# A change to a kernel

A Trainium2 kernel in raw Bass. Each change is traced through the code before it is run; then its result is given, and at the end why.

## The inputs

From the reference program:

~~~python
kernel_name = 'mk_hybrid_d1_jaxref_r8_591ad9'
~~~

The reference program's inputs, by name, type and shape:

~~~text
L0_attn_a_hidden_states: float32 [8, 512, 128]
L0_attn_a_ln_weight: float32 [128]
L0_attn_a_ln_bias: float32 [128]
L0_attn_a_k_weight: float32 [512, 128]
L0_attn_a_q_weight: float32 [512, 128]
L0_attn_a_bias: float32 [128]
L0_attn_b_w_qkv: float32 [384, 128]
L0_attn_b_w_out: float32 [128, 128]
L0_ffn_gate_w: float32 [128, 8]
L0_ffn_gate_b: float32 [8]
L0_ffn_w1: float32 [8, 128, 512]
L0_ffn_b1: float32 [8, 512]
L0_ffn_w2: float32 [8, 512, 128]
L0_ffn_b2: float32 [8, 128]
L0_ffn_ws1: float32 [128, 512]
L0_ffn_bs1: float32 [512]
L0_ffn_ws2: float32 [512, 128]
L0_ffn_bs2: float32 [128]
~~~

## The kernel

This version passes the check below. Parts that the changes do not touch are left out, as marked.

~~~python
from contextlib import ExitStack
import numpy as np
import concourse.bass as bass
from concourse import mybir
ALU = mybir.AluOpType
ACT = mybir.ActivationFunctionType
F32 = mybir.dt.float32
F16 = mybir.dt.float16
BF16 = mybir.dt.bfloat16
U32 = mybir.dt.uint32
I32 = mybir.dt.int32
AX = mybir.AxisListType
RMAX = bass.bass_isa.ReduceOp.max
P = 128
LN_EPS = 1e-5
HEADS, HEAD_DIM = 16, 8
E = 8
TPG = 4
GT = TPG * P
HB = 4
X_SCALE = 1024.0
ROW = 2 * P + 4
AT_DEST, AT_GATE = 2 * P, 2 * P + 2
HALF_PI = float(np.pi / 2)
CLIP = float(np.float32(1.0 - 1e-6))
ROOT_MAX = float(1.0 / np.sqrt(1.0 - CLIP * CLIP))
GUARD = float((1e-12 * np.pi ** 9) ** 2)
# ... lines 28 to 33 stand in the diff
    engine.wait_ge(semaphore, value)
def settle(engine, passed):
    engine.sem_inc(passed, 1)
def steps(engine, count, unroll, parts, table=None):
    most = max(lag for lag, _ in parts)
    first = unroll * (1 + -(-max(0, most - 1) // unroll)) if unroll > 2 else 2 * -(-(most + 1) // 2)
    loops = max(0, (count - first) // unroll)
    def straight(s):
        for lag, part in parts:
            u = s - lag
            if 0 <= u < count:
                part(u, u // unroll, u % unroll, *(table(u, 1) if table else ()))
    if loops < 2:
        for s in range(count + most):
            straight(s)
        return
    for s in range(first):
        straight(s)
    with engine.Fori(0, loops) as i:
        known = {}
        for k in range(unroll):
            for lag, part in parts:
                c = (k - lag) % unroll
                h = i + (first + k - lag - c) // unroll
                if table and k - lag not in known:
                    known[k - lag] = table(i * unroll + (first + k - lag), 1)[0]
                part(h * unroll + c, h, c, *([known[k - lag]] if table else ()))
    for s in range(first + loops * unroll, count + most):
        straight(s)
def build(nc, x_in, ln_w, ln_b, k_w, q_w, a_bias, w_qkv, w_out, gate_w, gate_b,
          w1, b1, w2, b2, ws1, bs1, ws2, bs2, out):
    B, S, D = x_in.shape
    NG = B * S // GT
    NT = NG * TPG
    TOK = NT * P
    assert D == P and S == GT
    REGION = TOK + RU
    UNITS = (2 * TOK + E * (RU - 1)) // RU
    UNITS = -(-UNITS // 4) * 4
    SPARE = UNITS - 2 * TOK // RU
    HT = NT // 2
    PADS = E + SPARE
    NA = 2 * NG
    EARLY = 4
    WE = (E + 1) * HB * P
    routed = nc.dram_tensor("routed_rows", [E * REGION + SPARE * RU, ROW // 2], I32).ap()
    results = nc.dram_tensor("expert_results", [2 * TOK + PADS * RU, D], F32).ap()
    ctx = ExitStack()
    with ctx:
        def sb(name, shape, dt=F32):
            return ctx.enter_context(nc.sbuf_tensor(name, shape, dt))
        def sem(name):
            return ctx.enter_context(nc.semaphore(name))
        X = sb("X", [P, NT, D])
# ... lines 88 to 91 left out
        def carve(shape):
            n = int(np.prod(shape))
            ap = big[:, carved[0]:carved[0] + n]
            carved[0] += n
            names = "abcd"[:len(shape)]
            sizes = dict(zip(names, shape))
            return ap.rearrange(f"p ({' '.join(names)}) -> p {' '.join(names)}", **sizes)
# ... lines 99 to 113 left out
        onesb, before = sb("onesb", [P, P], BF16), sb("before", [P, P], BF16)
# ... lines 115 to 123 left out
        S1, S2, SG, SH = (scl[:, i:i + 1] for i in range(4))
        INV1, INV2, INVG, SB = (scl[:, i:i + 1] for i in range(4, 8))
# ... lines 126 to 136 left out
        SC, RR = sb("SC", [P, 4, 1024]), sb("RR", [P, 4, 1024])
# ... lines 138 to 141 left out
        HF = SC
# ... lines 143 to 147 left out
        HH = carve([2 * HB * GT // 2]).bitcast(F16).rearrange("p (r b t) -> p r b t", r=2, b=HB)
        HL = carve([2 * HB * GT // 2]).bitcast(F16).rearrange("p (r b t) -> p r b t", r=2, b=HB)
        HHF, HLF = HH.rearrange("p r b t -> p r (b t)"), HL.rearrange("p r b t -> p r (b t)")
        CBS, CT = carve([2, TPG, E + 1]), carve([2, TPG, P])[0:E + 1]
        SLQ = sb("SLQ", [P, 4, TPG, 2], U32)
# ... lines 153 to 155 left out
        IXF, SLF = sb("IXF", [P, NT, 2]), sb("SLF", [P, NT, 2])
# ... lines 157 to 161 left out
        UE, UR, UM = sb("UE", [P, UNITS]), sb("UR", [P, UNITS]), sb("UM", [P, UNITS])
        URI = sb("URI", [P, UNITS], I32)
        UW, UB = sb("UW", [P, UNITS], I32), sb("UB", [P, UNITS], I32)
        routing_at = carved[0]
        LG, MX = carve([NT, E]), carve([NT, 8])
        IX = carve([NT, 8]).bitcast(U32)
        OH, CB2, EX, PLACE = carve([2, HT, E]), carve([2, HT, E]), carve([E, HT]), carve([HT, E])
# ... lines 169 to 179 stand in the diff
        QF, KF = carve([2, GT]), carve([2, TPG, D])
        QP, KP = carve([2, GT]), carve([2, TPG, D])
        QM, KM = YSQ, RN
        VF = carve([2, TPG, D + 1])
        KVM = carve([2, D + HEADS])
        NRM, RNR = carve([2, TPG, HEADS]), carve([2, TPG, HEADS])
        OB2 = carve([2, TPG, D])
        OT = carve([2, GT])
        assert carved[0] <= NA * 1024, carved[0]
# ... lines 189 to 199 stand in the diff
                ("value", (0, 0), (0, 0), (per, per))]
        for layer in range(2):
            if layer:
                USES.append(("linear", (3 * per, 3 * per), (2 * per, 2 * per), (2 * per, 2 * per)))
            for half in "ab":
# ... lines 205 to 211 stand in the diff
        def used(ring, part, slot):
            n = 0
            for name, *rings in USES:
                if name == part:
                    return n
                n += rings["ABC".index(ring)][slot]
            raise ValueError(part)
        def read(ring, part, slot, n):
            return used(ring, part, slot) + n + 1
        names = """x_loaded kw_loaded small_loaded w1_loaded w2_loaded consts_made
# ... lines 222 to 225 left out
            s_ready u_ready r_ready
            at_ready sq_ready p3_ready s6_ready p9_ready o_ready ss_ready rx_ready
            xh_ready xl_ready xt_ready gate_ready route_step pm_ready counts_ready places_ready
            gap_ready th_ready routed_out_ready rows_ready
# ... lines 230 to 239 stand in the diff
        ROUTE_STEPS = 2 * HT + 14
# ... lines 241 to 251 stand in the diff
            at = (n + NA - CHUNKS + 1) % NA
            return big[:, at * 1024:(at + 1) * 1024]
        def weight_part(c):
            return slice(c % (CHUNKS // 2) * 2 * WE // CHUNKS, (c % (CHUNKS // 2) + 1) * 2 * WE // CHUNKS)
# ... lines 256 to 258 left out
        def table_values(engine_type, table, stride):
            def values(u, n):
                _, found = nc.values_load_multi_w_load_instructions(
                    table[0:1, bass.ds(u, n)], [engine_type], min_val=0, max_val=(E - 1) * stride,
# ... lines 263 to 267 left out
        def _(sp):
            grouped = X[:].rearrange("p (g t) d -> p g t d", t=TPG)
            for half in range(2):
                mine = slice(half * NG // 2, (half + 1) * NG // 2)
                sp.dma_start(grouped[:, mine, :, :], x_view[:, mine, :, :]).then_inc(s["x_loaded"], 16)
            sp.dma_start(KW[:], k_w.rearrange("(b p) d -> p b d", p=P)).then_inc(s["kw_loaded"], 16)
# ... lines 274 to 280 left out
            for dst, src in small:
                sp.dma_start(dst, src).then_inc(s["small_loaded"], 16)
# ... lines 283 to 285 left out
            sp.dma_start(w1_stage[:, E * HB * P:WE], ws1).then_inc(s["w1_loaded"], 16)
            sp.dma_start(w2_stage[:, 0:E * HB * P].rearrange("p (e h d) -> p e h d", e=E, h=HB),
                         w2.rearrange("e (h p) d -> p e h d", p=P)).then_inc(s["w2_loaded"], 16)
            sp.dma_start(w2_stage[:, E * HB * P:WE].rearrange("p (h d) -> p h d", h=HB),
                         ws2.rearrange("(h p) d -> p h d", p=P)).then_inc(s["w2_loaded"], 16)
            for layer in range(2):
                sp.wait_ge(s["table_ready"], layer + 1)
                sp.wait_ge(s["pads_made"], 2)
                for e in range(E):
                    row = sp.value_load(PADI[0:1, e:e + 1], min_val=0, max_val=E * REGION - RU)
                    sp.dma_start(routed[bass.ds(row, RU), :].rearrange("(r p) n -> p r n", p=P),
                                 pad_rows[:, e, :, :].bitcast(I32)).then_inc(s["pads_stored"], 16)
                if layer == 0:
                    for t in range(SPARE):
                        r0 = E * REGION + t * RU
                        sp.dma_start(routed[r0:r0 + RU, :].rearrange("(r p) n -> p r n", p=P),
                                     pad_rows[:, E + t, :, :].bitcast(I32)).then_inc(s["pads_stored"], 16)
                sp.wait_ge(s["pads_stored"], 16 * (E * (layer + 1) + SPARE))
# ... lines 304 to 311 stand in the diff
                    sp.dma_start_transpose(XT2[:, k, :, :], unit[:, 0:2 * P]).then_inc(xt_turned[k], 16)
# ... lines 313 to 321 stand in the diff
                                 results_view[:, bass.ds(g, 1), :]).then_inc(yg_loaded[k], 16)
                steps(sp, NG, 4, [(0, load_results)])
            def store(g, h, k):
                sp.wait_ge(s["x_moe"], NG + 1 + g)
                sp.dma_start(out_view[:, bass.ds(g, 1), :, :],
                             grouped[:, bass.ds(g, 1), :, :]).then_inc(s["stored"], 16)
            steps(sp, NG, 2, [(0, store)])
            sp.wait_ge(s["stored"], 16 * NG)
        @block.gpsimd
        def _(pool):
            made = [0]
            def const(ins):
                made[0] += 1
                ins.then_inc(s["consts_made"], 1)
# ... lines 336 to 368 left out
            pool.wait_ge(s["k_squares"], HB)
            pool.tensor_scalar(kss[:], kss[:], 1e-24, None, ALU.max).then_inc(s["k_prepared"], 1)
            pool.wait_ge(s["k_prepared"], 1)
            power(krs[:], kss[:], HB).then_inc(s["k_rs"], 1)
# ... lines 373 to 386 left out
            def x_scale(n, h, k):
# ... lines 388 to 391 left out
                wait(pool, c_read[slot], used("C", "value", slot) + h)
# ... lines 393 to 401 left out
            pool.iota(pad_rows[:, :, :, AT_DEST:AT_GATE].bitcast(I32),
                      pattern=[[RU, PADS], [P, RS_TILES], [0, 1]], base=2 * TOK,
                      channel_multiplier=1).then_inc(s["pads_made"], 1)
            for layer in range(2):
                if layer:
                    pool.wait_ge(s["x_moe"], 1)
                    pool.memset(VF[:, :, :, D:D + 1], 1.0).then_inc(s["ones_made"], 1)
                def scatter(g, h, slot):
                    pool.wait_ge(s["rows_ready"], 4 * (layer * NG + g + 1))
                    settle(pool, s["pool_passed"])
                    for t in range(TPG):
                        for c in range(2):
                            pool.indirect_dma_start(
                                routed, bass.IndirectOffsetOnAxis(ap=SLQ[:, slot, t, c:c + 1], axis=0),
                                XHL[:, slot, t, c, :].bitcast(I32), None).then_inc(scattered[slot], 16)
# ... lines 417 to 430 stand in the diff
                act.wait_ge(s["var_ready"], n)
                act.activation(EST[:], VA[:], ACT.Abs_reciprocal_sqrt).then_inc(s["root_ready"], 1)
            act.wait_ge(s["kw_loaded"], 16)
            for b in range(HB):
                act.activation(junk[:, b, :], KW[:, b, :], ACT.Square,
                               accum_out=kss[:, b:b + 1]).then_inc(s["k_squares"], 1)
            def query_affine(g, h, k):
# ... lines 438 to 440 left out
                act.activation(YSQ[:, k, :], PBk[k][:], ACT.Square, scale=LNW[:],
                               bias=LNB[:]).then_inc(s["ysq_a"], 1)
                act.activation(QT[:, bass.ds(g * GT, GT)], PBk[k][:], ACT.Identity, scale=LNW[:],
                               bias=LNB[:]).then_inc(b_read[k], 1)
            def query_norm(g, h, k):
                act.wait_ge(s["norm_a"], g + 1)
                wait(act, s["qt_a"], g - 1)
                act.activation(RN[:, k, :], PC[k][:], ACT.Abs_reciprocal_sqrt,
                               bias=tiny[:]).then_inc(c_read[k], 1)
# ... lines 450 to 453 left out
            def score_square(n, h, k):
# ... lines 455 to 457 left out
                act.activation(SC[:, k, :], PA[k % 2][:], ACT.Square).then_inc(s["u_ready"], 1)
# ... lines 459 to 465 left out
            def angle(n, h, k):
                wait(act, s["p9_ready"], n - 3)
                act.activation(RR[:, k, :], z_slot(n), ACT.Arctan).then_inc(s["at_ready"], 1)
            def angle_square(n, h, k):
                act.wait_ge(s["at_ready"], n + 1)
                act.activation(SC[:, k, :], RR[:, k, :], ACT.Square, bias=halfpi[:]).then_inc(s["sq_ready"], 1)
            def sixth(n, h, k):
                act.wait_ge(s["p3_ready"], n + 1)
                act.activation(SC[:, k, :], RR[:, k, :], ACT.Square).then_inc(s["s6_ready"], 1)
# ... lines 475 to 484 left out
            act.wait_ge(s["k_squares"], HB)
# ... lines 486 to 492 left out
            for layer in range(2):
                if layer:
                    root(roots(2))
                    def lin_exp(g, h, k):
# ... lines 497 to 503 left out
                        act.activation(VF[:, k, :, 0:D], kv[:, :, D:2 * D], ACT.Copy).then_inc(a_read[k], 1)
                        act.wait_ge(s["l_q_ready"], g + 1)
                        wait(act, s["l_qf"], g - 1)
                        act.activation(QM[:, k, :], PC[k][:], ACT.Exp).then_inc(s["l_qe"], 1)
                        act.activation(QP[:, k, :], PC[k][:], ACT.Relu).then_inc(c_read[k], 1)
                    def lin_turn_out(g, h, k):
                        act.wait_ge(s["l_ot"], g + 1)
                        wait(act, s["l_fin"], g - 1)
                        act.activation(OT[:, k, :], PA[k][:, 0:GT], ACT.Copy).then_inc(a_read[k], 1)
                    def lin_turn_x(g, h, k):
                        act.wait_ge(s["l_xt"], g + 1)
                        wait(act, s["l_q_ready"], g - 1)
                        act.activation(XTF[:, k, :], PBk[k][:], ACT.Copy).then_inc(b_read[k], 1)
# ... lines 517 to 523 left out
                def turn(g, h, k, half):
                    n = layer * NG + g
                    act.wait_ge(s["xt_ready"], n + 1)
                    act.activation(XT[:, bass.ds(g, 1), :, :].rearrange("p a c t -> p (a c t)"),
                                   PBk[k][:].bitcast(F16), ACT.Copy).then_inc(b_read[k], 1)
                def shared_gelu(n, h, k, early=False):
# ... lines 530 to 534 left out
                    for b in range(2):
                        col = E * HB + 2 * (k % 2) + b
                        ins = act.activation(HF[:, k, b * GT:(b + 1) * GT], PA[k % 2][:, b * GT:(b + 1) * GT],
                                             ACT.Gelu, scale=INV1, bias=B1T[:, col:col + 1])
                    ins.then_inc(a_read[k % 2], 1)
                root(roots(1 + 2 * layer))
                wait(act, s["hl_ready"], layer * NA)
                wait(act, s["rhl_ready"], layer * UNITS)
# ... lines 543 to 554 left out
                def gates_slot(n, h, k):
# ... lines 556 to 559 left out
                    act.activation(CBS[:, slot, :, :], CB[:, bass.ds(g * TPG, TPG), :],
                                   ACT.Copy).then_inc(s["cbs_ready"], 1)
                def turn_gates(n, h, k):
# ... lines 563 to 567 left out
                    act.activation(CT[:, slot, :, :].rearrange("p t c -> p (t c)"),
                                   PBk[slot][0:E + 1, :], ACT.Copy).then_inc(b_read[slot], 1)
                act.wait_ge(s["routed_out_ready"], 2 * (layer + 1))
                steps(act, NA, 4, [(0, gates_slot), (0, shared_gelu), (1, turn_gates)])
# ... lines 572 to 586 stand in the diff
            pe.wait_ge(s["consts_made"], CONSTS)
            pe.wait_ge(s["k_normed"], HB)
            for b in range(HB):
                last = pe.transpose(PBk[0][:, b * P:(b + 1) * P], KW[:, b, :], ident[:])
            last.then_inc(s["setup_t"], 1)
            pe.wait_ge(s["small_loaded"], 16 * 12)
            for b in range(3):
                pe.transpose(PBk[1][:, b * P:(b + 1) * P], WQKV[:, b, :], ident[:])
            pe.transpose(PBk[1][:, 3 * P:4 * P], WO[:], ident[:]).then_inc(s["setup_t"], 1)
            nb = (E + 1) * HB
            pe.transpose(PC[0][:, 0:nb], B1R[:], ident[0:nb, 0:nb]).then_inc(s["setup_t"], 1)
            def query_turn(g, h, k):
                pe.wait_ge(s["xn_done"], TPG * (g + 1))
                wait(pe, b_read[k], used("B", "query", k) + h)
                for t in range(TPG):
                    last = pe.transpose(PBk[k][:, t * P:(t + 1) * P], XN[:, k, t, :], ident[:])
                last.then_inc(s["yt_a"], 1)
            def query_sum(g, h, k):
                pe.wait_ge(s["ysq_a"], g + 1)
                wait(pe, c_read[k], used("C", "query", k) + h)
                pe.matmul(PC[k][:], onesf[:], YSQ[:, k, :]).then_inc(s["norm_a"], 1)
            steps(pe, NG, 2, [(1, query_sum), (0, query_turn)])
            def score(n, h, k):
                wait(pe, s["qt_a"], 2 * h + k // 2 + 1)
                wait(pe, a_read[k % 2], used("A", "score", k % 2) + 2 * h + k // 2)
# ... lines 612 to 619 left out
            def value(n, h, k):
# ... lines 621 to 624 left out
                wait(pe, c_read[slot], used("C", "value", slot) + h)
# ... lines 626 to 631 left out
            for layer in range(2):
                if layer:
                    part = "linear"
                    def lin_kv(g, h, k):
                        pe.wait_ge(b_read[k], read("B", part, k, 2 * h))
                        wait(pe, a_read[k], used("A", part, k) + 3 * h)
# ... lines 638 to 641 left out
                    def lin_q(g, h, k):
                        wait(pe, c_read[k], used("C", part, k) + 2 * h)
                        pe.matmul(PC[k][:], WQKVT[:, 0:D], XTF[:, k, :]).then_inc(s["l_q_ready"], 1)
                    def lin_state(g, h, k):
                        pe.wait_ge(s["l_kf"], g + 1)
                        pe.wait_ge(a_read[k], read("A", part, k, 3 * h))
                        wait(pe, b_read[k], used("B", part, k) + 2 * h + 1)
# ... lines 649 to 652 left out
                    def lin_out(g, h, k):
                        pe.wait_ge(b_read[k], read("B", part, k, 2 * h + 1))
                        pe.wait_ge(s["l_qf"], g + 1)
                        wait(pe, a_read[k], used("A", part, k) + 3 * h + 1)
# ... lines 657 to 660 left out
                    def lin_turn_out(g, h, k):
                        pe.wait_ge(a_read[k], read("A", part, k, 3 * h + 1))
# ... lines 663 to 665 left out
                    def lin_turn_x(g, h, k):
                        pe.wait_ge(s["xn_done"], 2 * NT + TPG * (g + 1))
                        wait(pe, b_read[k], used("B", part, k) + 2 * h)
# ... lines 669 to 671 left out
                    def lin_project(g, h, k):
                        pe.wait_ge(a_read[k], read("A", part, k, 3 * h + 2))
                        wait(pe, c_read[k], used("C", part, k) + 2 * h + 1)
# ... lines 675 to 680 left out
                def turn(g, h, k, half):
                    gp, n = f"gate{layer}{half}", layer * NG + g
                    pe.wait_ge(s["xl_ready"], n + 1)
                    wait(pe, b_read[k], used("B", gp, k) + h)
# ... lines 685 to 692 left out
                def gate(g, h, k, half):
                    gp = f"gate{layer}{half}"
                    pe.wait_ge(b_read[k], read("B", gp, k, h))
                    wait(pe, c_read[k], used("C", gp, k) + h)
# ... lines 697 to 702 left out
                sp_ = f"shared{layer}"
                def shared_up(n, h, k, early=False):
# ... lines 705 to 707 left out
                    wait(pe, a_read[k % 2], used("A", sp_, k % 2) + 2 * h + k // 2)
# ... lines 709 to 720 left out
                for half in range(2):
# ... lines 722 to 726 left out
                    for ring, weights, done in ((0, onesb, "counts_ready"), (1, before, "places_ready")):
                        wait(pe, c_read[ring], used("C", f"route{layer}{'ab'[half]}", ring))
                        pe.matmul(PC[ring][:, 0:HT * E], weights[:], pm).then_inc(s[done], 1)
                def gate_turn(n, h, k):
# ... lines 731 to 734 left out
                    wait(pe, b_read[slot], used("B", sp_, slot) + h)
# ... lines 736 to 738 left out
                def shared_down(n, h, k):
# ... lines 740 to 743 left out
                    wait(pe, c_read[slot], used("C", sp_, slot) + h)
                    pe.wait_ge(b_read[slot], read("B", sp_, slot, h))
                    for t in range(TPG):
                        o = PC[slot][:, t * D:(t + 1) * D]
                        for b in range(HB):
                            c = (E * HB + b) * P
                            hh, hl = HH[:, slot, b, t * P:(t + 1) * P], HL[:, slot, b, t * P:(t + 1) * P]
                            pe.matmul(o, hh, W2H[:, c:c + P], start=(b == 0), stop=False)
                            pe.matmul(o, hh, W2L[:, c:c + P], start=False, stop=False)
                            pe.matmul(o, hl, W2H[:, c:c + P], start=False, stop=False)
# ... lines 754 to 767 stand in the diff
                    last.then_inc(s["rh_ready"], 1)
# ... lines 769 to 788 stand in the diff
            xg = lambda g: bass.ds(g * TPG, TPG)
            def tile_rows(t):
                return X[:, bass.ds(t, 1), :].rearrange("p a d -> p (a d)")
            def bn(norm, g):
                for t in range(TPG):
                    dve.bn_stats(BN[:, bass.ds(g * TPG + t, 1), :].rearrange("p a n -> p (a n)"),
                                 tile_rows(g * TPG + t)).then_inc(s["bn_done"], 1)
            stat_steps = [0]
            def statistics(norm):
                dve.wait_ge(s["bn_done"], NT * (norm + 1))
                wait(dve, s["xn_done"], NT * norm)
                def step(ins):
                    stat_steps[0] += 1
                    ins.then_inc(s["stat_step"], 1)
# ... lines 803 to 837 left out
            def query(g, h, k):
                dve.wait_ge(c_read[k], read("C", "query", k, h))
# ... lines 840 to 847 left out
            dve.tensor_copy(KT[:], PBk[0][:]).then_inc(b_read[0], 1)
            dve.wait_ge(s["setup_t"], 2)
            dve.tensor_copy(WOT[:], PBk[1][:, 3 * P:4 * P]).then_inc(s["wot_copied"], 1)
            dve.tensor_copy(WQKVT[:], PBk[1][:, 0:3 * P]).then_inc(b_read[1], 1)
            dve.wait_ge(s["setup_t"], 3)
            dve.tensor_copy(B1T[:], PC[0][:, 0:(E + 1) * HB]).then_inc(c_read[0], 1)
# ... lines 854 to 869 left out
            dve.wait_ge(c_read[0], 1)
# ... lines 871 to 874 left out
            def scale(ins):
                made[0] += 1
                ins.then_inc(s["scales_made"], 1)
# ... lines 878 to 901 left out
            def tangent(n, h, k):
# ... lines 903 to 905 left out
                dve.scalar_tensor_tensor(z_slot(n), SC[:, k, :], ROOT_MAX, PA[k % 2][:], ALU.min,
                                         ALU.mult).then_inc(a_read[k % 2], 1)
# ... lines 908 to 917 left out
            def ninth(n, h, k):
# ... lines 919 to 921 left out
                dve.tensor_tensor(PB[:, slot, 2 * (k % 2):2 * (k % 2) + 2, :].rearrange("p b t -> p (b t)"),
                                  RR[:, k, :], SC[:, k, :], ALU.mult).then_inc(s["p9_ready"], 1)
            def add_values(n, h, k):
# ... lines 925 to 929 left out
                for t in range(TPG):
                    row = X[:, bass.ds(g * TPG + t, 1), :].rearrange("p a d -> p (a d)")
                    last = dve.scalar_tensor_tensor(row, PC[slot][:, t * D:(t + 1) * D],
                                                    RX[:, slot, t:t + 1], row, ALU.mult, ALU.add)
                last.then_inc(c_read[slot], 1)
                dve.wait_ge(c_read[slot], read("C", "value", slot, h))
                settle(dve, s["dve_passed"])
                bn(1, g)
# ... lines 938 to 944 stand in the diff
                        dve.wait_ge(c_read[k], read("C", "linear", k, 2 * h + 1))
                        settle(dve, s["dve_passed"])
                        bn(3, g)
                    def lin_normalise(g, h, k):
# ... lines 949 to 951 left out
                    def lin_elu(g, h, k):
# ... lines 953 to 957 left out
                        dve.wait_ge(c_read[k], read("C", "linear", k, 2 * h))
# ... lines 959 to 961 left out
                    def lin_mask(g, h, k):
# ... lines 963 to 966 left out
                        dve.tensor_scalar(KVM[:, k, D:D + HEADS], mask[:, D:D + HEADS],
                                          PBk[k][:, D:D + 1], None, ALU.mult).then_inc(b_read[k], 1)
                    def lin_divide(g, h, k):
# ... lines 970 to 977 left out
                        dve.tensor_tensor(OB2[:, k, :, :].rearrange("p t (n e) -> p t n e", n=HEADS),
                                          o[:, :, 0:D].rearrange("p t (n e) -> p t n e", n=HEADS),
                                          RNR[:, k, :, :].unsqueeze(3).to_broadcast([P, TPG, HEADS, HEAD_DIM]),
                                          ALU.mult).then_inc(a_read[k], 1)
                    def lin_add(g, h, k):
                        dve.wait_ge(s["l_fin"], g + 1)
                        dve.tensor_tensor(X[:, xg(g), :], PC[k][:].rearrange("p (t d) -> p t d", t=TPG),
                                          X[:, xg(g), :], ALU.add).then_inc(c_read[k], 1)
# ... lines 986 to 999 left out
                def logits(g, h, k, half):
                    n = layer * NG + g
                    dve.wait_ge(s["gate_ready"], n + 1)
                    dve.scalar_tensor_tensor(
                        LG[:, xg(g), :], PC[k][:, 0:TPG * E].rearrange("p (t e) -> p t e", t=TPG), INVG,
                        GB[:].unsqueeze(1).to_broadcast([P, TPG, E]), ALU.mult, ALU.add).then_inc(c_read[k], 1)
                def routing(half):
# ... lines 1007 to 1010 left out
                    def step(*several):
                        for ins in several:
                            n[0] += 1
                            ins.then_inc(s["route_step"], 1)
# ... lines 1015 to 1017 left out
                    for k in range(2):
                        dve.wait_ge(c_read[k], read("C", f"gate{layer}{letter}", k, per // 2 - 1))
# ... lines 1020 to 1039 left out
                    dve.tensor_tensor(PADF[:], EX[:, :, HT - 1], tiles[:, :, HT - 1],
                                      ALU.add).then_inc(c_read[0], 1)
                    dve.wait_ge(s["places_ready"], done)
                    dve.tensor_tensor(PLACE, PC[1][:, 0:HT * E].rearrange("p (t e) -> p t e", t=HT),
                                      EX.rearrange("p e t -> p t e"), ALU.add).then_inc(c_read[1], 1)
                    for k in range(2):
                        dve.wait_ge(c_read[k], read("C", rt, k, 0))
                    step(*[dve.tensor_tensor(SLT[:, c, :, :], PLACE, OH[:, c, :, :], ALU.mult)
                           for c in range(2)])
                    for c in range(2):
                        ins = dve.tensor_reduce(SLF[:, mine, c], SLT[:, c, :, :], AX.X, ALU.add)
                        if c == 0:
                            step(ins)
                    ins.then_inc(s["routed_out_ready"], 1)
                    assert n[0] == done * ROUTE_STEPS, n[0]
                    dve.wait_ge(s["routed_out_ready"], done)
                def rows(g):
# ... lines 1057 to 1066 left out
                def shared_split(n, h, k):
                    m, slot = layer * NA + n, k // 2
                    dve.wait_ge(a_read[k % 2], read("A", sp_, k % 2, 2 * h + k // 2))
# ... lines 1070 to 1073 left out
                    dve.tensor_scalar(HH[:, slot, b, :], hf, SH, None, ALU.mult).then_inc(s["hh_ready"], 1)
# ... lines 1075 to 1077 left out
                def shared_add(n, h, k):
# ... lines 1079 to 1082 left out
                    dve.scalar_tensor_tensor(X[:, xg(g), :], PC[slot][:].rearrange("p (t d) -> p t d", t=TPG),
                                             INV2, X[:, xg(g), :], ALU.mult, ALU.add).then_inc(c_read[slot], 1)
                def table():
                    n = [layer * TABLE_STEPS]
                    def step(ins):
                        n[0] += 1
                        ins.then_inc(s["table_step"], 1)
                        dve.wait_ge(s["table_step"], n[0])
                    one = slice(0, 1)
                    step(dve.tensor_tensor(CN[one], PADF[one], region_of[one], ALU.subtract))
# ... lines 1093 to 1100 stand in the diff
                    step(dve.tensor_tensor_scan(CUM[one], onesf[one, 0:E], NTF[one], 0.0, ALU.mult, ALU.add))
                    step(dve.tensor_scalar(JUMP[one], NTF[one], float(-RU), float(REGION), ALU.mult, ALU.add))
                    step(dve.memset(UE[one], 0.0))
                    step(dve.tensor_scalar(UR[one], unit_no[one], float(RU), None, ALU.mult))
# ... lines 1105 to 1110 left out
                    step(dve.tensor_scalar(UW[one], UE[one], float(E - 1), float(HB * P), ALU.min, ALU.mult))
                    step(dve.tensor_scalar(UB[one], UE[one], float(E - 1), float(HB), ALU.min, ALU.mult))
                    assert n[0] == (layer + 1) * TABLE_STEPS
                    dve.tensor_copy(URI[one], UR[one]).then_inc(s["table_ready"], 1)
                def later_rows(n, h, k):
                    if isinstance(n, int) and n in rows_at:
                        rows(rows_at[n])
# ... lines 1118 to 1122 left out
                steps(dve, NG // 2, 2, of_half(0, *gates))
                routing(0)
                rows(0)
                rows(1)
                steps(dve, NG // 2, 2, of_half(1, *gates))
                rows(2)
                rows(3)
                routing(1)
                rows(4)
# ... lines 1132 to 1163 stand in the diff
                    dve.wait_ge(c_read[k % 2], read("C", sp_, k % 2, 2 * h + k // 2))
                    x = X[:, xg(g), :]
                    y = YG[:, k, :].rearrange("p (t c d) -> p t c d", t=TPG, c=2)
                    dve.tensor_tensor(x, y[:, :, 0, :], x, ALU.add).then_inc(s["x_moe1"], 1)
                    dve.wait_ge(s["x_moe1"], n + 1)
                    dve.tensor_tensor(x, y[:, :, 1, :], x, ALU.add).then_inc(s["x_moe"], 1)
                if layer:
                    steps(dve, NG, 4, [(0, combine)])
                else:
                    def bn_combined(g, h, k):
                        dve.wait_ge(s["x_moe"], g + 1)
                        settle(dve, s["dve_passed"])
                        bn(2, g)
                    steps(dve, NG, 4, [(0, combine), (1, bn_combined)])
# ... lines 1178 to 1197 left out
~~~

## The check

Each version is built for the chip and then run in the instruction-level simulator with its race detector on. The run must end, and the outputs must be finite and agree with the reference within bounds. A version can fail by a data race, a semaphore race, a deadlock, NaN or inf, wrong values, a read of memory that it has not written, or a refusal by the build. The simulator fills memory that was never written with NaN and refuses most reads of bytes that still belong to an earlier tile.

## Change 1, to the kernel above

~~~diff
--- before.py
+++ after.py
@@ -28,6 +28,7 @@
 CHUNKS = 8
 RS_TILES = 2
 RU = RS_TILES * P
+RING = 6
 def wait(engine, semaphore, value):
     if isinstance(value, int) and value <= 0:
         return
@@ -169,11 +170,13 @@
         SLT = CB2
         assert carved[0] <= NA * 1024, carved[0]
         carved[0] = routing_at
-        XT2 = carve([4 * RU]).bitcast(F16).rearrange("p (u c t) -> p u c t", u=4, c=2)
-        TAIL = carve([4 * RS_TILES * (ROW - 2 * P) // 2]).bitcast(F16).rearrange("p (u r n) -> p u r n", u=4,
-                                                                                r=RS_TILES)
-        YT = carve([4, RS_TILES, D])
-        DG = sb("DG", [P, 4, RS_TILES, 2], U32)
+        XT2 = carve([RING * RU]).bitcast(F16).rearrange("p (u c t) -> p u c t", u=RING, c=2)
+        TAIL = carve([RING * RS_TILES * (ROW - 2 * P) // 2]).bitcast(F16).rearrange("p (u r n) -> p u r n", u=RING,
+                                                                                   r=RS_TILES)
+        YT = RR[:].rearrange("p k n -> p (k n)")[:, 0:RING * RU].rearrange("p (u r d) -> p u r d", u=RING, r=RS_TILES)
+        HH3 = HHF.rearrange("p r n -> p (r n)")[:, 0:3 * HB * RU].rearrange("p (u n) -> p u n", u=3)
+        HL3 = HLF.rearrange("p r n -> p (r n)")[:, 0:3 * HB * RU].rearrange("p (u n) -> p u n", u=3)
+        DG = sb("DG", [P, RING, RS_TILES, 2], U32)
         YG = RR
         assert carved[0] <= NA * 1024, carved[0]
         carved[0] = parts_at
@@ -189,11 +192,16 @@
         PA = [ctx.enter_context(nc.psum_tensor(f"PA{i}", [P, 1024], F32)) for i in range(2)]
         PBk = [ctx.enter_context(nc.psum_tensor(f"PB{i}", [P, 512], F32)) for i in range(2)]
         PC = [ctx.enter_context(nc.psum_tensor(f"PC{i}", [P, 512], F32)) for i in range(2)]
+        def up_out(k, b):
+            if k % 3 == 2:
+                return PBk[b // 2][:, b % 2 * RU:(b % 2 + 1) * RU]
+            return PA[k % 3][:, b * RU:(b + 1) * RU]
+        def down_out(k):
+            return PC[k % 2][:, 0:RU]
         a_read = [sem(f"a_read{i}") for i in range(2)]
         b_read = [sem(f"b_read{i}") for i in range(2)]
         c_read = [sem(f"c_read{i}") for i in range(2)]
         per = NG // 2
-        half_units = UNITS // 2
         USES = [("setup", (0, 0), (1, 1), (1, 0)),
                 ("query", (0, 0), (per, per), (per, per)),
                 ("score", (NA // 2, NA // 2), (0, 0), (0, 0)),
@@ -205,7 +213,9 @@
                 USES += [(f"gate{layer}{half}", (0, 0), (per // 2,) * 2, (per // 2,) * 2),
                          (f"route{layer}{half}", (0, 0), (0, 0), (1, 1))]
             USES += [(f"shared{layer}", (NA // 2, NA // 2), (per, per), (per, per)),
-                     (f"routed{layer}", (half_units,) * 2, (0, 0), (half_units,) * 2)]
+                     (f"routed{layer}", (0, 0), (0, 0), (0, 0))]
+        def turns(layer, k):
+            return layer * (-(-(UNITS - k) // RING))
         def of_half(half, *parts):
             g0 = NG // 2 * half
             return [(lag, lambda g, h, k, part=part: part(g0 + g, h, k, "ab"[half])) for lag, part in parts]
@@ -230,10 +240,11 @@
             cbs_ready cbt_ready scattered0 scattered1 scattered2 scattered3
             h1_ready hh_ready hl_ready y_ready
             table_step table_ready pads_made pads_stored
-            xt_turned0 xt_turned1 xt_turned2 xt_turned3 tail_loaded0 tail_loaded1 tail_loaded2
-            tail_loaded3 rh_ready rhh_ready
-            rhl_ready ro_ready dst_ready result_stored0 result_stored1 result_stored2
-            result_stored3 yg_loaded0 yg_loaded1 yg_loaded2 yg_loaded3 x_moe1 x_moe
+            xt_turned0 xt_turned1 xt_turned2 xt_turned3 xt_turned4 xt_turned5
+            tail_loaded0 tail_loaded1 tail_loaded2 tail_loaded3 tail_loaded4 tail_loaded5
+            rh_ready gelu_done rhh_ready rhl_ready ro_ready dst_ready out_done
+            result_stored0 result_stored1 result_stored2 result_stored3 result_stored4 result_stored5
+            yg_loaded0 yg_loaded1 yg_loaded2 yg_loaded3 x_moe1 x_moe
             l_xt l_q_ready l_kv_ready l_qe l_ke l_qf l_kf l_vf
             l_state l_kvm l_out l_nrm l_rnr l_ot l_fin ones_made stored""".split()
         s = {n: sem(n) for n in names}
@@ -241,11 +252,11 @@
         CONSTS, SCALE_STEPS, TABLE_STEPS = 23, 10, 35
         def roots(norm):
             return norm + 2
-        xt_turned = [s[f"xt_turned{i}"] for i in range(4)]
-        tail_loaded = [s[f"tail_loaded{i}"] for i in range(4)]
+        xt_turned = [s[f"xt_turned{i}"] for i in range(RING)]
+        tail_loaded = [s[f"tail_loaded{i}"] for i in range(RING)]
         yg_loaded = [s[f"yg_loaded{i}"] for i in range(4)]
         scattered = [s[f"scattered{i}"] for i in range(4)]
-        result_stored = [s[f"result_stored{i}"] for i in range(4)]
+        result_stored = [s[f"result_stored{i}"] for i in range(RING)]
         def angles_done(engine, n, h, k):
             engine.wait_ge(a_read[k % 2], read("A", "score", k % 2, 2 * h + k // 2))
         def z_slot(n):
@@ -304,8 +315,8 @@
                 for k in range(4):
                     sp.wait_ge(scattered[k], 16 * 2 * TPG * (NG // 4) * (layer + 1))
                 def load_rows(u, h, k):
-                    wait(sp, s["rh_ready"], layer * UNITS + u - 3)
-                    wait(sp, s["dst_ready"], layer * UNITS + u - 3)
+                    wait(sp, s["rh_ready"], layer * UNITS + u - RING + 1)
+                    wait(sp, s["dst_ready"], layer * UNITS + u - RING + 1)
                     row = sp.value_load(URI[0:1, bass.ds(u, 1)], min_val=0,
                                         max_val=E * REGION + (SPARE - 1) * RU)
                     unit = routed[bass.ds(row, RU), :].bitcast(F16)
@@ -313,9 +324,9 @@
                     sp.dma_start(TAIL[:, k, :, :].bitcast(I32),
                                  routed[bass.ds(row, RU), P:ROW // 2].rearrange(
                                      "(r p) n -> p r n", p=P)).then_inc(tail_loaded[k], 16)
-                steps(sp, UNITS, 4, [(0, load_rows)])
-                for k in range(4):
-                    sp.wait_ge(result_stored[k], 16 * RS_TILES * (UNITS // 4) * (layer + 1))
+                steps(sp, UNITS, RING, [(0, load_rows)])
+                for k in range(RING):
+                    sp.wait_ge(result_stored[k], 16 * RS_TILES * turns(layer + 1, k))
                 def load_results(g, h, k):
                     wait(sp, s["x_moe"], layer * NG + g - 3)
                     sp.dma_start(YG[:, bass.ds(k, 1), :],
@@ -417,14 +428,13 @@
                 steps(pool, NG, 4, [(0, scatter)])
                 def store_results(u, h, k):
                     n = layer * UNITS + u
-                    pool.wait_ge(c_read[k % 2], read("C", f"routed{layer}", k % 2, 2 * h + k // 2))
-                    pool.wait_ge(s["dst_ready"], n + 1)
+                    pool.wait_ge(s["out_done"], n + 1)
                     settle(pool, s["pool_passed"])
                     for r in range(RS_TILES):
                         pool.indirect_dma_start(
                             results, bass.IndirectOffsetOnAxis(ap=DG[:, k, r, 0:1], axis=0),
                             YT[:, k, r, :], None).then_inc(result_stored[k], 16)
-                steps(pool, UNITS, 4, [(0, store_results)])
+                steps(pool, UNITS, RING, [(0, store_results)])
         @block.scalar
         def _(act):
             def root(n):
@@ -572,15 +582,15 @@
                 def routed_gelu(u, h, k, b1_at):
                     m = layer * UNITS + u
                     act.wait_ge(s["rh_ready"], m + 1)
-                    wait(act, s["rhl_ready"], m - 3)
+                    wait(act, s["rhl_ready"], m - 2)
                     settle(act, s["act_passed"])
                     for b in range(HB):
-                        ins = act.activation(HF[:, k, b * RU:(b + 1) * RU], PA[k % 2][:, b * RU:(b + 1) * RU],
+                        ins = act.activation(HF[:, k % 3, b * RU:(b + 1) * RU], up_out(k, b),
                                              ACT.Gelu, scale=INV1, bias=B1T[:, bass.ds(b1_at + b, 1)])
-                    ins.then_inc(a_read[k % 2], 1)
+                    ins.then_inc(s["gelu_done"], 1)
                 act.wait_ge(s["table_ready"], layer + 1)
                 act.wait_ge(s["hl_ready"], (layer + 1) * NA)
-                steps(act, UNITS, 4, [(0, routed_gelu)],
+                steps(act, UNITS, RING, [(0, routed_gelu)],
                       table_values(mybir.EngineType.Activation, UB, HB))
         @block.tensor
         def _(pe):
@@ -754,14 +764,14 @@
                         last = pe.matmul(o, CT[:, slot, t, :], B2A[:], start=False, stop=True)
                     last.then_inc(s["y_ready"], 1)
                 steps(pe, NA, 4, [(0, shared_up), (1, gate_turn), (2, shared_down)])
-                rp = f"routed{layer}"
                 def routed_up(u, h, k, w_at):
-                    pe.wait_ge(xt_turned[k], 16 * (layer * (UNITS // 4) + h + 1))
-                    wait(pe, a_read[k % 2], used("A", rp, k % 2) + 2 * h + k // 2)
+                    m = layer * UNITS + u
+                    pe.wait_ge(xt_turned[k], 16 * (turns(layer, k) + h + 1))
+                    wait(pe, s["gelu_done"], m - 2)
                     xh, xl = XT2[:, k, 0, :], XT2[:, k, 1, :]
                     for b in range(HB):
-                        o = PA[k % 2][:, b * RU:(b + 1) * RU]
-                        at = bass.ds(w_at + b * P, P)
+                        o = up_out(k, b)
+                        at = bass.ds(pe.snap(w_at + b * P), P)
                         pe.matmul(o, W1H[:, at], xh, start=True, stop=False)
                         pe.matmul(o, W1H[:, at], xl, start=False, stop=False)
                         last = pe.matmul(o, W1L[:, at], xh, start=False, stop=True)
@@ -769,20 +779,20 @@
                 def routed_down(u, h, k, w_at):
                     m = layer * UNITS + u
                     pe.wait_ge(s["rhl_ready"], m + 1)
-                    wait(pe, c_read[k % 2], used("C", rp, k % 2) + 2 * h + k // 2)
+                    wait(pe, s["out_done"], m - 1)
                     blocks = [bass.ds(pe.snap(w_at + b * P), P) for b in range(HB)]
                     for r in range(RS_TILES):
-                        o = PC[k % 2][:, r * D:(r + 1) * D]
+                        o = down_out(k)[:, r * D:(r + 1) * D]
                         for b in range(HB):
                             rows = slice(b * RU + r * P, b * RU + (r + 1) * P)
-                            hh, hl = HHF[:, k % 2, rows], HLF[:, k % 2, rows]
+                            hh, hl = HH3[:, k % 3, rows], HL3[:, k % 3, rows]
                             at = blocks[b]
                             pe.matmul(o, hh, W2H[:, at], start=(b == 0), stop=False)
                             pe.matmul(o, hl, W2H[:, at], start=False, stop=False)
                             last = pe.matmul(o, hh, W2L[:, at], start=False, stop=(b == HB - 1))
                     last.then_inc(s["ro_ready"], 1)
                 pe.wait_ge(s["table_ready"], layer + 1)
-                steps(pe, UNITS, 4, [(0, routed_up), (2, routed_down)],
+                steps(pe, UNITS, RING, [(0, routed_up), (3, routed_down)],
                       table_values(mybir.EngineType.PE, UW, HB * P))
         @block.vector
         def _(dve):
@@ -938,7 +948,7 @@
             steps(dve, NA, 4, [(3, ninth), (0, third), (7, add_values)])
             statistics(1)
             for layer in range(2):
-                sp_, rp = f"shared{layer}", f"routed{layer}"
+                sp_ = f"shared{layer}"
                 if layer:
                     part = "linear"
                     def lin_bn(g, h, k):
@@ -1093,8 +1103,8 @@
                     step(dve.tensor_scalar(CNI[one], CN[one], float(RU - 1), None, ALU.add))
                     if layer:
                         dve.wait_ge(s["pads_stored"], 16 * (E * layer + SPARE))
-                        for k in range(4):
-                            dve.wait_ge(result_stored[k], 16 * RS_TILES * (UNITS // 4) * layer)
+                        for k in range(RING):
+                            dve.wait_ge(result_stored[k], 16 * RS_TILES * turns(layer, k))
                     step(dve.tensor_copy(PADI[one], PADF[one]))
                     step(dve.tensor_scalar(NTI[one], CNI[one], RU.bit_length() - 1, None, ALU.logical_shift_right))
                     step(dve.tensor_copy(NTF[one], NTI[one]))
@@ -1132,32 +1142,31 @@
                 wait(dve, s["rhl_ready"], layer * UNITS)
                 steps(dve, NA, 4, [(3, shared_add), (0, later_rows), (0, shared_split), (0, later_table)])
                 def routed_dest(u, h, k):
-                    m = layer * UNITS + u
-                    dve.wait_ge(tail_loaded[k], 16 * (layer * (UNITS // 4) + h + 1))
-                    wait(dve, result_stored[k], 16 * RS_TILES * (layer * (UNITS // 4) + h))
+                    dve.wait_ge(tail_loaded[k], 16 * (turns(layer, k) + h + 1))
+                    wait(dve, result_stored[k], 16 * RS_TILES * (turns(layer, k) + h))
                     dve.tensor_copy(DG[:, k, :, :].rearrange("p r n -> p (r n)"),
                                     TAIL[:, k, :, :].bitcast(U32).rearrange("p r n -> p (r n)")).then_inc(
                                         s["dst_ready"], 1)
                 def routed_split(u, h, k):
                     m = layer * UNITS + u
-                    dve.wait_ge(a_read[k % 2], read("A", rp, k % 2, 2 * h + k // 2))
-                    wait(dve, s["ro_ready"], m - 1)
-                    dve.tensor_scalar(HHF[:, k % 2, 0:HB * RU], HF[:, k, 0:HB * RU], SH, None,
+                    dve.wait_ge(s["gelu_done"], m + 1)
+                    wait(dve, s["ro_ready"], m - 2)
+                    dve.tensor_scalar(HH3[:, k % 3, :], HF[:, k % 3, 0:HB * RU], SH, None,
                                       ALU.mult).then_inc(s["rhh_ready"], 1)
                     dve.wait_ge(s["rhh_ready"], m + 1)
-                    dve.scalar_tensor_tensor(HLF[:, k % 2, 0:HB * RU], HF[:, k, 0:HB * RU], SH, HHF[:, k % 2, 0:HB * RU],
+                    dve.scalar_tensor_tensor(HL3[:, k % 3, :], HF[:, k % 3, 0:HB * RU], SH, HH3[:, k % 3, :],
                                              ALU.mult, ALU.subtract).then_inc(s["rhl_ready"], 1)
                 def routed_out(u, h, k):
                     m = layer * UNITS + u
                     dve.wait_ge(s["ro_ready"], m + 1)
                     dve.wait_ge(s["dst_ready"], m + 1)
-                    wait(dve, result_stored[k], 16 * RS_TILES * (layer * (UNITS // 4) + h))
+                    wait(dve, result_stored[k], 16 * RS_TILES * (turns(layer, k) + h))
                     settle(dve, s["dve_passed"])
                     dve.scalar_tensor_tensor(YT[:, k, :, :],
-                                             PC[k % 2][:, 0:RU].rearrange("p (r d) -> p r d", r=RS_TILES), INV2,
+                                             down_out(k).rearrange("p (r d) -> p r d", r=RS_TILES), INV2,
                                              DG[:, k, :, 1:2].bitcast(F32).to_broadcast([P, RS_TILES, D]),
-                                             ALU.mult, ALU.mult).then_inc(c_read[k % 2], 1)
-                steps(dve, UNITS, 4, [(1, routed_dest), (1, routed_split), (2, routed_out)])
+                                             ALU.mult, ALU.mult).then_inc(s["out_done"], 1)
+                steps(dve, UNITS, RING, [(1, routed_dest), (1, routed_split), (3, routed_out)])
                 def combine(g, h, k):
                     n = layer * NG + g
                     dve.wait_ge(yg_loaded[k], 16 * (layer * NG // 4 + h + 1))
~~~

### Trace

1. The diff, hunk by hunk.
 - `RING = 6` is added.
 - XT2, TAIL and DG grow from 4 to 6 slots. YT leaves the carve for RR words 0 to 1535. HH3 and HL3 give 3 slots over HHF and HLF.
 - `up_out` rotates PA[0], PA[1] and the PB pair; `down_out` is PC[k%2]. The `USES` entry for routed becomes zero, and `turns` is added.
 - Semaphores: xt_turned, tail_loaded and result_stored go to 6 each; `gelu_done` and `out_done` are new.
 - SP: `load_rows` waits at u-5, and the final result_stored waits use `turns(layer + 1, k)`.
 - Pool: `store_results` waits on `out_done` only.
 - ACT: `routed_gelu` waits rhl_ready at m-2, writes HF[k%3] and increments `gelu_done`.
 - PE: `routed_up` waits `gelu_done` at m-2 and snaps its offsets; `routed_down` waits `out_done` at m-1 and has lag 3.
 - DVE: rp goes, the table waits change, dest/split/out use the new slots, and `routed_out` has lag 3.

2. Space. XT2 is 6*256 = 1536 words (was 1024) and TAIL is 6*2*4//2 = 24 (was 16); YT's 1024 words are gone. The carve shrinks by 504 words, and DG grows by 32 bytes. Eight semaphores are added; their total and that of SBUF cannot be formed from the printed lines. HH3 takes 3*4*256 = 3072 f16 of the 4096 in `p (r n)`, and YT takes 1536 of RR's 4096 words. All views are in bounds. XT2 slots start 1024 bytes apart, so the transpose alignment is unchanged.

3. `steps` with unroll 6. With lags up to 3, first = 6*(1+1) = 12; with lag 0 alone it is 6. In the loop at k=0, lag 3: c = 3 and h = i + (12-3-3)/6 = i+1, so u = 6i+9, which is right. Smallest wait values in loops: load u=6 gives 1, gelu u=6 or later gives at least 4, and down u=9 gives 8. None is negative. UNITS need not divide by 6: the tail runs straight with k = u % 6. As 6 is a multiple of 2 and 3, k%2 = u%2 and k%3 = u%3.

4. Slot counts across layers. `turns(layer, k)` is ceil((UNITS-k)/6) per layer, the exact number of units in slot k. For UNITS=40, slots 0 to 3 get 7 and the others 6. Could an in-flight neighbour on the same semaphore fill the count? The next store in slot k follows `out_done` for that unit, and `routed_out` first waits for the earlier 32*h. The next load in slot k waits for rh_ready and dst_ready of unit u-6, whose readers waited for the earlier load. One generation is in flight at a time.
 At layer 1, u=0, the u-5 wait alone would not cover UNITS=40 (slot 0 was last unit 36, the value is 35). SP has already passed `sp.wait_ge(result_stored[k], 16 * RS_TILES * turns(layer + 1, k))` for every slot, which implies every up and dest is done.

5. PSUM within the routed stage. up(m) writes set k%3 after `gelu_done` reaches m-2, so gelu(m-3) has finished. Gelu waits for rh_ready m+1, on the last matmul of the unit; PE matmuls complete in order per the Trainium skill's TensorE page. Each PA is two banks and each PB one, so up(m+1) and gelu(m) never share a bank. Two groups per bank run one after the other, so a `start=True` only clears bits of a finished group. down(m) writes PC[m%2] after out(m-2). The reader out(m-1) is in the other bank.

6. PSUM at the seam with the shared stage, where the `a_read` and `c_read` waits were removed. For layer 0, u=0, `wait(pe, s["gelu_done"], m - 2)` is skipped.
 - PB: the last shared_downs wait `pe.wait_ge(b_read[slot], read("B", sp_, slot, h))` in both slots, on PE ahead of up(2). Closed.
 - PA: PE runs the last shared_down first, and it reads HH and HL for all four blocks of the last group. The split that wrote them waits `a_read[k % 2]` for the gelu. The hl wait itself lies in lines 740-743, not printed, but that read cannot be ordered without it.
 - PC: down(0) skips `out_done`. It waits rhl_ready m+1, from routed_split, which is behind every shared_add in DVE's queue. The PSUM page calls that queue strict FIFO, and the kernel also lets one increment on the last of several DVE instructions stand for them all (`last.then_inc(c_read[slot], 1)`). Ordered.

7. PSUM at the seam into layer 1. `linear` counts no longer include routed reads, and routed no longer increments a_read or c_read, so the totals agree. PE's first linear write follows xn_done. That follows combine, yg_loaded, all result_stored, hence all gelus and outs.

8. HH3 and HF. split(m) writes HH3[k%3] after ro_ready m-2, so down(m-3) is finished. Unit 1 now writes HHF's r=0 second half and unit 2 r=1. Could shared_down still be reading? All shared_adds precede on DVE and consume shared_down's results, so those reads are over. gelu(m) overwrites HF[k%3] after split(m-3)'s second instruction, and ACT waited for `hl_ready` of all NA units first.

9. YT in RR. Attention's RR readers end with ninth on DVE, whose inputs come after sixth. YG loads start only after all result_stored, so no store reads YT then; layer 1's outs follow combine on DVE, which waited yg_loaded. Out(u) waits for the store of u-6. Lines 138-141 could hold another alias of RR; nothing printed shows one.

10. XT2 slots 4 and 5 now cover words 1024 to 1535, formerly TAIL and part of YT, over routing temporaries. Loads start after all scatters, which follow every rows_ready, and the last rows come after both routings. The bytes are dead by then.

11. The removed dst_ready wait in store_results: DG is written by dest, out waits `dst_ready` m+1, and its increment of `out_done` follows. Covered.

12. Deadlock. On PE step s: up(s) needs gelu(s-3) and load(s); load(s) needs up(s-6) and dest(s-6). down(s-3) needs split(s-3) and out(s-5). On DVE step s: split(s-1) needs gelu(s-1) and down(s-4); out(s-3) needs down(s-3), at PE step s after up(s). By its own waits up(s) needs no DVE work later than split(s-6) and dest(s-6), at step s-5. No cycle, and the drain steps shrink the same way.

13. The snap in `routed_up` matches the one `routed_down` already had. Table values stay live about three steps, so a few more registers. The Trainium skill does not give a register count.

14. Weighing. No fault is met in the printed lines. The riskiest new access is routed_up(0) into PA with its a_read wait gone; shared_down's need for the last split closes it. Next is YT over RR, closed by SP's waits on all six result_stored. The forecast is a pass, with the remaining doubt in unseen aliases and register pressure.

Verdict before the run: it passes the check (chance of passing: 80 in 100).

### Result

The version passed the check.

## Why change 1 passed

A near version failed with a data race:

~~~text
PsumBankConflict: PSUM bank conflict (core 0): DVE READ(PC0) and the earlier PE WRITE(PC0) both use PSUM bank 6, partitions 0-31, and nothing orders them: the earlier instruction is PE instruction #1038 and engine DVE is only synchronized with PE instructions through #1021.
Prior Instruction I-5278 :  PE Matmult out=[dt.float32@PC0_set+256:[[512, 128], [1, 128]]] in=[dt.float16@W2H_set:R[PE_tmp_5275][[4608, 128], [1, 128]], dt.float16@big_set+22016:[[32768, 128], [1, 128]]] start_tensor_calc=False stop_tensor_calc=False tile_size=(128, 128) tile_position=(0, 0) 
[cut]
~~~

From that version to this one:

~~~diff
--- before.py
+++ after.py
@@ -198,5 +198,5 @@
             return PA[k % 3][:, b * RU:(b + 1) * RU]
         def down_out(k):
-            return PC[k % 3 // 2][:, k % 3 % 2 * RU:(k % 3 % 2 + 1) * RU]
+            return PC[k % 2][:, 0:RU]
         a_read = [sem(f"a_read{i}") for i in range(2)]
         b_read = [sem(f"b_read{i}") for i in range(2)]
@@ -780,5 +780,5 @@
                     m = layer * UNITS + u
                     pe.wait_ge(s["rhl_ready"], m + 1)
-                    wait(pe, s["out_done"], m - 2)
+                    wait(pe, s["out_done"], m - 1)
                     blocks = [bass.ds(pe.snap(w_at + b * P), P) for b in range(HB)]
                     for r in range(RS_TILES):
~~~

Each PC tensor is one PSUM bank. Routed outputs now rotate on `PC[k % 2][:, 0:RU]`, and `wait(pe, s["out_done"], m - 1)` holds down(m) until out(m-2) has finished. RING is 6, so k%2 equals the unit's parity even across the ring wrap. While out(m-1) reads one PC, down(m) writes the other, and both PC tensors are separate banks.

The near version packed three slots as `PC[k % 3 // 2]` with halves chosen by `k % 3 % 2`, and waited only `m - 2`. Units with k%3 of 0 and 1 then shared PC0, columns 0-255 and 256-511. down(m) could write one half while out(m-1) read the other. Disjoint columns do not help: the message names bank 6, partitions 0-31, and the PSUM page gives the rule as bank by 32-partition quadrant, whatever the address.

The printed write, `PC0_set+256`, fits a k%3 = 1 unit; the one reader of PC0 that the `m - 2` wait leaves open for it is out of the k%3 = 0 unit just before it. The message names no iteration. Only PE instructions through #1021 were ordered before that read, while the write is #1038.

The message and the PSUM page agree. The near version on a chip is not run.

The trace in hindsight. The forecast was right. Step 5 decided it: "down(m) writes PC[m%2] after out(m-2). The reader out(m-1) is in the other bank." That is the line on which the near version differs. Step 14 ranked the PA seam riskier, but step 5 had already closed PC. 

Step 6 inferred the hl wait behind lines 740-743, which are not printed. Step 8 took shared_add's wait from left-out lines, step 9 left aliases in lines 138-141 open, and step 13 had no register count. The pass settles those doubts for the simulator and the build only.

To carry over. When a ring of PSUM outputs is deepened, map every slot to its bank and check that the write for unit m waits for each reader still in that bank, since disjoint columns of one bank and quadrant still collide.
